# Rework of the kernel's closing phase: how the two accumulators are added to the residual rows, which engine adds them, and the order of the output stores

A Trainium2 kernel in raw Bass, reviewed for correctness before it was run.

## The reference

~~~python
import numpy as np
import jax
import jax.numpy as jnp
def _softmax(x, axis=-1):
    return jax.nn.softmax(x, axis=axis)
def _gelu(x):
    return jax.nn.gelu(x, approximate=True)
def _silu(x):
    return jax.nn.silu(x)
def _sigmoid(x):
    return jax.nn.sigmoid(x)
def _layernorm(x, axis=-1, eps=1e-05):
    m = jnp.mean(x, axis=axis, keepdims=True)
    v = jnp.var(x, axis=axis, keepdims=True)
    return (x - m) / jnp.sqrt(v + eps)
def _scatter_add(tgt, idx, src, axis=0):
    return tgt.at[idx].add(src)
def _segment_sum(src, seg, n):
    return jax.ops.segment_sum(src, seg, n)
kernel_name = 'mk_prb_d1_jaxref_r8_c2b5ee'
def setup_inputs(seed: int=0):
    np.random.seed(seed)
    _w = jnp.asarray
    def _L0_attn_setup():
        import jax, jax.numpy as jnp
        import numpy as np
        D_MODEL = 128
        NUM_HEADS = 16
        DEPTH = D_MODEL // NUM_HEADS
        EPS_LN = 0.001
        EPS_QK = 1e-06
        def _split_heads(t):
            B, L, _ = t.shape
            return t.reshape(B, L, NUM_HEADS, DEPTH).transpose(0, 2, 1, 3)
        def _forward(x, Wq, bq, Wk, bk, Wv, bv, Wq2, bq2, Wk2, bk2, Wv2, bv2, Wo, bo, gamma, beta):
            B, L, _ = x.shape
            q = x @ Wq + bq
            k = x @ Wk + bk
            v = x @ Wv + bv
            q = _split_heads(q @ Wq2 + bq2)
            k = _split_heads(k @ Wk2 + bk2)
            v = _split_heads(v @ Wv2 + bv2)
            q = jax.nn.elu(q) + 1.0
            k = jax.nn.elu(k) + 1.0
            S = jnp.einsum('bhld,bhle->bhde', k, q)
            out = jnp.einsum('bhmd,bhde->bhme', v, S)
            qks = jnp.einsum('bhld,bhld->bhl', q, k) + EPS_QK
            out = out / qks[..., None]
            out = out.transpose(0, 2, 1, 3).reshape(B, L, D_MODEL)
            out = out @ Wo + bo
            y = x + out
            mu = jnp.mean(y, axis=-1, keepdims=True)
            var = jnp.var(y, axis=-1, keepdims=True)
            return gamma * (y - mu) * jax.lax.rsqrt(var + EPS_LN) + beta
        key = jax.random.key(seed)
        ks = jax.random.split(key, 16)
        s = 1.0 / np.sqrt(D_MODEL)
        def W(k):
            return jax.random.normal(k, (D_MODEL, D_MODEL), jnp.float32) * s
        def b(k):
            return jnp.zeros((D_MODEL,), jnp.float32)
        return {'x': jax.random.normal(ks[0], (4, 512, D_MODEL), jnp.float32), 'Wq': W(ks[1]), 'bq': b(ks[1]), 'Wk': W(ks[2]), 'bk': b(ks[2]), 'Wv': W(ks[3]), 'bv': b(ks[3]), 'Wq2': W(ks[4]), 'bq2': b(ks[4]), 'Wk2': W(ks[5]), 'bk2': b(ks[5]), 'Wv2': W(ks[6]), 'bv2': b(ks[6]), 'Wo': W(ks[7]), 'bo': b(ks[7]), 'gamma': jnp.ones((D_MODEL,), jnp.float32), 'beta': jnp.zeros((D_MODEL,), jnp.float32)}
    _L0_attn_in = _L0_attn_setup()
    def _L0_ffn_setup():
        import jax, jax.numpy as jnp
        import numpy as np
        TOPK = 8
        NUM_EXPERTS = 64
        FFN = 384
        CAPACITY = 160
        def _swiglu(x, w1, w2):
            h = x @ w1.T
            x1, x2 = jnp.split(h, 2, axis=-1)
            return x1 * jax.nn.silu(x2) @ w2.T
        key = jax.random.key(seed)
        ks = jax.random.split(key, 6)
        B, S, H = (1, 64, 128)
        scale = 0.02
        return {'hidden_states': jax.random.normal(ks[0], (B, S, H), jnp.float32), 'wg': jax.random.normal(ks[1], (NUM_EXPERTS, H), jnp.float32) * scale, 'shared_w1': jax.random.normal(ks[2], (2 * FFN, H), jnp.float32) * scale, 'shared_w2': jax.random.normal(ks[3], (H, FFN), jnp.float32) * scale, 'expert_w1': jax.random.normal(ks[4], (NUM_EXPERTS, 2 * FFN, H), jnp.float32) * scale, 'expert_w2': jax.random.normal(ks[5], (NUM_EXPERTS, H, FFN), jnp.float32) * scale}
    _L0_ffn_in = _L0_ffn_setup()
    _d = {'L0_attn_x': _L0_attn_in['x'], 'L0_attn_Wq': _L0_attn_in['Wq'], 'L0_attn_bq': _L0_attn_in['bq'], 'L0_attn_Wk': _L0_attn_in['Wk'], 'L0_attn_bk': _L0_attn_in['bk'], 'L0_attn_Wv': _L0_attn_in['Wv'], 'L0_attn_bv': _L0_attn_in['bv'], 'L0_attn_Wq2': _L0_attn_in['Wq2'], 'L0_attn_bq2': _L0_attn_in['bq2'], 'L0_attn_Wk2': _L0_attn_in['Wk2'], 'L0_attn_bk2': _L0_attn_in['bk2'], 'L0_attn_Wv2': _L0_attn_in['Wv2'], 'L0_attn_bv2': _L0_attn_in['bv2'], 'L0_attn_Wo': _L0_attn_in['Wo'], 'L0_attn_bo': _L0_attn_in['bo'], 'L0_attn_gamma': _L0_attn_in['gamma'], 'L0_attn_beta': _L0_attn_in['beta'], 'L0_ffn_wg': _L0_ffn_in['wg'], 'L0_ffn_shared_w1': _L0_ffn_in['shared_w1'], 'L0_ffn_shared_w2': _L0_ffn_in['shared_w2'], 'L0_ffn_expert_w1': _L0_ffn_in['expert_w1'], 'L0_ffn_expert_w2': _L0_ffn_in['expert_w2']}
    _x0 = _d['L0_attn_x']
    _d['L0_attn_x'] = jax.random.normal(jax.random.fold_in(jax.random.key(seed), 1), (16, 256, 128), dtype=_x0.dtype)
    del _x0
    return _d
def reference(L0_attn_x, L0_attn_Wq, L0_attn_bq, L0_attn_Wk, L0_attn_bk, L0_attn_Wv, L0_attn_bv, L0_attn_Wq2, L0_attn_bq2, L0_attn_Wk2, L0_attn_bk2, L0_attn_Wv2, L0_attn_bv2, L0_attn_Wo, L0_attn_bo, L0_attn_gamma, L0_attn_beta, L0_ffn_wg, L0_ffn_shared_w1, L0_ffn_shared_w2, L0_ffn_expert_w1, L0_ffn_expert_w2):
    def _L0_attn_ref(x, Wq, bq, Wk, bk, Wv, bv, Wq2, bq2, Wk2, bk2, Wv2, bv2, Wo, bo, gamma, beta):
        import jax, jax.numpy as jnp
        import numpy as np
        D_MODEL = 128
        NUM_HEADS = 16
        DEPTH = D_MODEL // NUM_HEADS
        EPS_LN = 0.001
        EPS_QK = 1e-06
        def _split_heads(t):
            B, L, _ = t.shape
            return t.reshape(B, L, NUM_HEADS, DEPTH).transpose(0, 2, 1, 3)
        def _forward(x, Wq, bq, Wk, bk, Wv, bv, Wq2, bq2, Wk2, bk2, Wv2, bv2, Wo, bo, gamma, beta):
            B, L, _ = x.shape
            q = x @ Wq + bq
            k = x @ Wk + bk
            v = x @ Wv + bv
            q = _split_heads(q @ Wq2 + bq2)
            k = _split_heads(k @ Wk2 + bk2)
            v = _split_heads(v @ Wv2 + bv2)
            q = jax.nn.elu(q) + 1.0
            k = jax.nn.elu(k) + 1.0
            S = jnp.einsum('bhld,bhle->bhde', k, q)
            out = jnp.einsum('bhmd,bhde->bhme', v, S)
            qks = jnp.einsum('bhld,bhld->bhl', q, k) + EPS_QK
            out = out / qks[..., None]
            out = out.transpose(0, 2, 1, 3).reshape(B, L, D_MODEL)
            out = out @ Wo + bo
            y = x + out
            mu = jnp.mean(y, axis=-1, keepdims=True)
            var = jnp.var(y, axis=-1, keepdims=True)
            return gamma * (y - mu) * jax.lax.rsqrt(var + EPS_LN) + beta
        return _forward(x, Wq, bq, Wk, bk, Wv, bv, Wq2, bq2, Wk2, bk2, Wv2, bv2, Wo, bo, gamma, beta)
    def _L0_ffn_ref(hidden_states, wg, shared_w1, shared_w2, expert_w1, expert_w2):
        import jax, jax.numpy as jnp
        import numpy as np
        TOPK = 8
        NUM_EXPERTS = 64
        FFN = 384
        CAPACITY = 160
        def _swiglu(x, w1, w2):
            h = x @ w1.T
            x1, x2 = jnp.split(h, 2, axis=-1)
            return x1 * jax.nn.silu(x2) @ w2.T
        B, S, H = hidden_states.shape
        T = B * S
        x = hidden_states.reshape(T, H)
        shared_out = _swiglu(x, shared_w1, shared_w2)
        logits = x.astype(jnp.float32) @ wg.T
        gates = jax.nn.softmax(logits, axis=-1)
        w_topk, idx_topk = jax.lax.top_k(gates, TOPK)
        denom = jnp.maximum(w_topk.sum(-1, keepdims=True), jnp.finfo(jnp.float32).eps)
        w_topk = w_topk / denom
        A = T * TOPK
        flat_e = idx_topk.reshape(A)
        flat_w = w_topk.reshape(A)
        flat_t = jnp.repeat(jnp.arange(T), TOPK)
        order = jnp.argsort(flat_e)
        se, st, sw = (flat_e[order], flat_t[order], flat_w[order])
        counts = jnp.zeros(NUM_EXPERTS, jnp.int32).at[flat_e].add(1)
        starts = jnp.cumsum(counts) - counts
        rank = jnp.arange(A) - starts[se]
        valid = rank < CAPACITY
        buf = jnp.zeros((NUM_EXPERTS, CAPACITY, H), x.dtype).at[se, rank].set(x[st], mode='drop')
        h = jnp.einsum('ech,efh->ecf', buf, expert_w1)
        x1, x2 = jnp.split(h, 2, axis=-1)
        out = jnp.einsum('ecf,ehf->ech', x1 * jax.nn.silu(x2), expert_w2)
        y = out[se, jnp.clip(rank, 0, CAPACITY - 1)]
        y = jnp.where(valid[:, None], y * sw[:, None].astype(y.dtype), 0.0)
        combined = jnp.zeros((T, H), x.dtype).at[st].add(y)
        return (shared_out + combined).reshape(B, S, H)
    x = L0_attn_x
    xn = _layernorm(x, axis=-1)
    x = x + _L0_attn_ref(xn, L0_attn_Wq, L0_attn_bq, L0_attn_Wk, L0_attn_bk, L0_attn_Wv, L0_attn_bv, L0_attn_Wq2, L0_attn_bq2, L0_attn_Wk2, L0_attn_bk2, L0_attn_Wv2, L0_attn_bv2, L0_attn_Wo, L0_attn_bo, L0_attn_gamma, L0_attn_beta) + _L0_ffn_ref(xn, L0_ffn_wg, L0_ffn_shared_w1, L0_ffn_shared_w2, L0_ffn_expert_w1, L0_ffn_expert_w2)
    return x
_drawn_inputs = setup_inputs
def setup_inputs(seed=0):
    import zlib
    import numpy as np
    out = dict(_drawn_inputs(seed))
    spreads = {'L0_attn_bq': (0.0, 0.8),
     'L0_attn_bk': (0.0, 0.752),
     'L0_attn_bv': (0.0, 0.57),
     'L0_attn_bq2': (0.0, 0.8),
     'L0_attn_bk2': (0.0, 0.8),
     'L0_attn_bv2': (0.0, 0.421),
     'L0_attn_bo': (0.0, 2.0),
     'L0_attn_gamma': (1.0, 0.2),
     'L0_attn_beta': (0.0, 0.655)}
    factors = {'L0_ffn_wg': 8.0,
     'L0_ffn_shared_w1': 8.0,
     'L0_ffn_shared_w2': 8.0,
     'L0_ffn_expert_w1': 8.0,
     'L0_ffn_expert_w2': 8.0}
    for name, (base, spread) in spreads.items():
        noise = np.random.default_rng([zlib.crc32(name.encode()), seed]).standard_normal(out[name].shape)
        drawn = base * np.exp(spread * noise) if base else spread * noise
        out[name] = jnp.asarray(drawn.astype(out[name].dtype))
    for name, factor in factors.items():
        out[name] = (out[name] * factor).astype(out[name].dtype)
    return out
~~~

## The kernel before

This version passed the check below.

Parts that the change does not touch are left out, as marked.

~~~python
import concourse.bass as bass
from concourse import mybir
from contextlib import ExitStack
def at_least(engine, semaphore, count):
    if count > 0:
        engine.wait_ge(semaphore, count)
def block_kernel(nc, x, weights_d, vectors_d, shared_w, expert_w, const_d, out):
    fp32, fp16, bf16, i32 = mybir.dt.float32, mybir.dt.float16, mybir.dt.bfloat16, mybir.dt.int32
    ALU, ACT, AX = mybir.AluOpType, mybir.ActivationFunctionType, mybir.AxisListType
    P = 128
    B, L, D = x.shape
    T = B * L
    NT = T // P
    TB = L // P
    E = expert_w.shape[0]
    M = 4
    NG = E // M
    CAP, TOPK = 160, 8
    REST = CAP - P
    FC = expert_w.shape[2] // P // 3
    ROW = D + E
    H, DH = 16, D // 16
    EPS_LN, EPS_ATT, EPS_QK = 1e-5, 1e-3, 1e-6
    LOW = -3.0e38
    BEHIND = 21
    RB = 4
    NR = NT // RB
    HALF = NT // 2
    WARM = 18
    ROUTED, EARLY, LATE = 4, 8, 10
    assert NG == B and M * NT == P and P + REST == CAP
    unit = {g: EARLY + g for g in range(NG - 3)}
    unit[NG - 1] = EARLY + NG - 3
    assert EARLY + len(unit) + LATE == NT
    pieces = [(0, 8), (8, 16), (16, 24), (24, 28), (28, 32)]
    gated = pieces[:3] + [(24, 32)]
# ... lines 37 to 40 left out
    ups += [('s', unit[NG - 1])]
    ups += [('s', s) for s in range(NT - LATE, NT)]
    up_at = {u: n for n, u in enumerate(ups)}
    downs = [('s', s) for s in range(ROUTED)] + [('fold',), ('fold bias',)] + [('s', s) for s in range(ROUTED, EARLY)]
    for g in range(NG):
        downs += [('e', g - 1, 3)] * (g > 0)
        downs += [('e', g, 0), ('e', g, 1), ('e', g, 2)]
        downs += [('e', g, 3)] * (g == NG - 1) + [('s', unit.get(g))] * (g in unit)
    downs += [('s', s) for s in range(NT - LATE, NT)]
    down_at = {u: n for n, u in enumerate(downs)}
    x_uses = [('rows', r) for r in range(NR)] + [('table', 0), ('table', 1), ('first', 0), ('second', 0)]
    a_uses = [('counts', r) for r in range(NR)] + [('table', 0), ('table', 1)]
    q_uses = [('logits', r) for r in range(NR)]
    v_uses = [('first counts',)]
    for g in range(NG):
        x_uses += [('pair', g)] + [('table', 2)] * (g == 0) + [('table', g + 3)] * (g + 3 < NG) + [('first', g + 1)] * (g + 1 < NG)
        a_uses += [('rest', g - 1), ('sum', g - 1)] * (g > 0) + [('table', 2)] * (g == 0) + [('same', g)] + [('table', g + 3)] * (g + 3 < NG)
        q_uses += [('qk', g)] * (g > 0) + [('out', g), ('project', g)]
        v_uses += [('values', g), ('kq', g), ('out T', g)]
    a_uses += [('rest', NG - 1), ('sum', NG - 1)]
    x_at, a_at, q_at, v_at = ({u: n for n, u in enumerate(uses)} for uses in (x_uses, a_uses, q_uses, v_uses))
    scatters = [(0, 0), (0, 1), (0, 2)]
    for g in range(1, NG):
        scatters += [(g - 1, 3), (g, 0), (g - 1, M), (g, 1), (g, 2)]
    scatters += [(NG - 1, 3), (NG - 1, M)]
    adds_to = {u: max(n, 1) % 2 for n, u in enumerate(scatters)}
    def of_pool(t):
        return t >= 2 * RB and t % RB == RB - 1
    def normalised(end):
        pools = sum(of_pool(t) for t in range(end))
        return end - pools, pools
    QUAD = 4
    ctx = ExitStack()
    with ctx:
        def sb(name, shape, dt=fp32):
            return ctx.enter_context(nc.sbuf_tensor(name, shape, dt))
        def sem(name):
            return ctx.enter_context(nc.semaphore(name))
        def dram(name, shape, dt=fp32):
            return nc.dram_tensor(name, shape, dt, kind="Internal").ap()
        xng = dram("xng", [T + P, ROW])
        cum_d = dram("cum_d", [E, NT, P], fp16)
        acc = [dram(f"acc{k}", [T + P, D]) for k in range(2)]
        cpack = sb("cpack", [P, const_d.shape[1]])
        k = 0
        def const(width):
            nonlocal k
            k += width
            return cpack[:, k - width:k]
        ident, upper_f, before_f = const(P), const(P), const(P)
# ... lines 91 to 111 left out
        shw = sb("shw", [P, 9 * P])
        x_sb = sb("x_sb", [P, NT, D])
        xn = sb("xn", [P, NT, D])
        xT = sb("xT", [P, NT * P])
# ... lines 116 to 131 left out
        thr, cnt = (sb(n, [P, M + 1]) for n in ("thr", "cnt"))
        unused = sb("unused", [P, NR + 2])
        le = sb("le", [P, M + 1, P], fp16)
        nar = sb("nar", [P, P + 2 * (M + 1)])
# ... lines 136 to 143 left out
        with ExitStack() as routing:
            diag = routing.enter_context(nc.sbuf_tensor("diag", [P, NT * (P + 1)], bf16))
            step = routing.enter_context(nc.sbuf_tensor("step", [P, NT, M, NT], bf16))
# ... lines 147 to 159 left out
        bank = [ctx.enter_context(nc.psum_tensor(f"bank{i}", [P, 512], fp32)) for i in range(8)]
        Y, X, A, AQ, AV = bank[3:8]
        s_const, s_w, s_vec, s_shw = sem("const_in"), sem("weights_in"), sem("vectors_in"), sem("shared_in")
        s_ident, s_wg = sem("ident_in"), sem("gate_weights_in")
        x_in = [sem(f"x_in{r}") for r in range(NR)]
        x_first = sem("x_in_first_half")
        acc_set, pad_set, xn_out = [sem(f"acc_set{i}") for i in range(2)], sem("pad_set"), [sem(f"xn_out{r}") for r in range(NR)]
        gw_out = sem("gates_out")
        cum_out = [sem(f"cum_out{r}") for r in range(NR)]
        cumB_in, cumB_clear = [sem(f"counts_in{k}") for k in range(3)], sem("counts_cleared")
        w_in = [[sem(f"expert_up{p}_{m}") for m in range(M)] for p in range(2)]
        wd_in = [[sem(f"expert_down{p}_{m}") for m in range(M)] for p in range(2)]
        g_in = [[sem(f"gathered{p}_{m}") for m in range(M + 1)] for p in range(2)]
        s_sc = [sem(f"scattered{m}") for m in range(M + 1)]
        acc_in = [[sem(f"acc_in{k}_{h}") for h in range(M)] for k in range(2)]
        out_sem = sem("out_done")
        half_set, zeros_set, betas_set, ones_set, cast_done, step_set, diag_set = (sem(n) for n in
            ("half_set", "zeros_set", "betas_set", "ones_set", "cast_done", "step_set", "diag_zeroed"))
# ... lines 178 to 180 left out
        top_ready, left_ready, mask_ready = sem("top_ready"), sem("left_ready"), sem("mask_ready")
        topm_ready, lgm_ready, etop_ready, ex_ready, tsum_ready, wt_ready, gw_ready = (sem(n) for n in
            ("topm_ready", "logits_less_max", "exp_top_ready", "exp_ready", "tsum_ready", "wt_ready", "gw_ready"))
        diag_ready, bounds_done, within_full, cum0_done, qk0_full, qk0_done = (sem(n) for n in
            ("diag_ready", "bounds_done", "first_within_full", "cum0_done", "first_qk_full", "first_qk_done"))
        jb_done, hot_step, table_step, cnt_step, idx_ready = (sem(n) for n in
            ("jb_done", "hot_step", "table_step", "positions_counted", "idx_ready"))
        small_done, v_ready = sem("small_copied"), sem("rest_tokens")
        x_full, x_done, a_full, a_done, q_full, q_done, v_full, v_done, y_full, y_done = (sem(n) for n in
            ("x_full", "x_done", "a_full", "a_done", "q_full", "q_done", "v_full", "v_done", "y_full", "y_done"))
        h2_full, h1_full, si_done, ac_done = sem("h2_full"), sem("h1_full"), sem("silu_done"), sem("act_done")
        xr_done, wr_step, wrest_done = sem("rest_rows_copied"), sem("wrest_step"), sem("wrest_done")
        vrep_ready, dup_step, idxr_ready = sem("vrep_ready"), sem("dup_step"), sem("idx_rest_ready")
        eu_ready, f_ready, qk_ready, qks_step, rq_ready = (sem(n) for n in
            ("eu_ready", "f_ready", "qk_product", "qks_step", "rq_ready"))
        y_stat, y_aggr, var2_ready, rstd2_ready, yg_ready, res_done = (sem(n) for n in
            ("y_stat", "y_aggr", "var2_ready", "rstd2_ready", "yg_ready", "res_done"))
        std2_ready, last_ready = sem("std2_ready"), sem("last_rstd2_ready")
        sum_done, both_done, fin_done = sem("first_added"), sem("accumulators_added"), sem("fin_done")
        block = ctx.enter_context(nc.Block())
        xr = x.rearrange("b (j p) d -> p (b j) d", p=P)
        xng_x = xng[0:T, 0:D].rearrange("(p n) d -> p n d", n=NT)
        xng_g = xng[0:T, D:ROW].rearrange("(p n) d -> p n d", n=NT)
        acc_n = [a[0:T, :].rearrange("(p n) d -> p n d", n=NT) for a in acc]
        out_n = out[0:T, :].rearrange("(n p) d -> p n d", p=P)
        def tiles(r):
            return slice(RB * r, RB * r + RB)
        def wait_normalised(engine, end):
            by_act, by_pool = normalised(end)
            engine.wait_ge(xn_ready, by_act)
            at_least(engine, xp_ready, by_pool)
        def h_view(n, which, width):
            return bank[(2 * n + 2 - which) % 3][:, 0:FC * width].rearrange("p (c n) -> p c n", c=FC)
        N_ACC = -(-((T + P) * D // P) // 1024)
        NA = NT // M
        def acc_back(k, r):
            h = RB * r // NA
            return ew[k][h][:, 0:NA * D].rearrange("p (n d) -> p n d", d=D)[:, RB * r - NA * h:RB * r - NA * h + RB, :]
        @block.sync
        def _(sp):
            def x_block(r):
                first = RB // 2 if r == 0 else 0
                sp.dma_start(x_sb[:, RB * r + first:RB * r + RB, :], xr[:, RB * r + first:RB * r + RB, :]).then_inc(x_in[r], 16)
            def up_weights(g, m):
                sp.dma_start(ew[g % 2][m][:, 0:6 * P], expert_w[M * g + m, :, 0:6 * P]).then_inc(w_in[g % 2][m], 16)
            def down_weights(g, m):
                sp.dma_start(ew[g % 2][m][:, 6 * P:], expert_w[M * g + m, :, 6 * P:]).then_inc(wd_in[g % 2][m], 16)
            sp.dma_start(x_sb[:, 0:RB // 2, :], xr[:, 0:RB // 2, :]).then_inc(x_first, 16)
            x_block(0)
            sp.dma_start(cpack[:, 0:P], const_d[:, 0:P]).then_inc(s_ident, 16)
# ... lines 231 to 245 left out
            def fill(i, k):
                flat = acc[i].rearrange("(p r) d -> p (r d)", p=P)
                n = min(1024, flat.shape[1] - k)
                sp.dma_start(flat[:, k:k + n], (betas, zeros)[i][:, 0:n]).then_inc(acc_set[i], 16)
            def counts_in(q):
# ... lines 251 to 255 left out
            def cum_store(r):
                sp.wait_ge(a_done, a_at['counts', r] + 1)
                sp.dma_start(cum_d[:, tiles(r), :], cum[:, r % 4, :, :]).then_inc(cum_out[r], 16)
            def gates_store(h):
                sp.wait_ge(gw_ready, h + 1)
                n = slice(*gated[h])
                sp.dma_start(xng_g[:, n, :], lg[:, n, :]).then_inc(gw_out, 16)
            for r in range(NR):
                wait_normalised(sp, RB * (r + 1))
                sp.dma_start(xng_x[:, tiles(r), :], xn[:, tiles(r), :]).then_inc(xn_out[r], 16)
                if r == 2:
                    sp.wait_ge(zeros_set, 1)
# ... lines 268 to 273 left out
            for h in range(len(gated)):
                gates_store(h)
            cum_store(NR - 1)
            sp.wait_ge(cumB_clear, 16)
            for r in range(NR):
                sp.wait_ge(cum_out[r], 16)
            for q in range(1, 3):
                counts_in(q)
            sp.wait_ge(betas_set, 1)
            for k in range(0, 1024 * N_ACC, 1024):
                sp.wait_ge(h1_full, up_at['e', 0, min(k // 1024, 2)] + 1)
                fill(0, k)
                if k == 0:
                    counts_in(3)
            for g in range(NG - 1):
# ... lines 289 to 297 left out
                sp.wait_ge(h1_full, up_at['e', g, 2] + 1)
                up_weights(g + 1, 2)
                sp.wait_ge(y_full, down_at['e', g, 1] + 1)
                down_weights(g + 1, 1)
                sp.wait_ge(h1_full, up_at['s', unit[g]] + 1 if g in unit else up_at['e', g, 2] + 1)
                up_weights(g + 1, 3)
                sp.wait_ge(h1_full, up_at['e', g, 3] + 1)
                down_weights(g + 1, 2)
                sp.wait_ge(y_full, down_at['e', g, 2] + 1)
                down_weights(g + 1, 3)
            def acc_landed(k):
                sp.wait_ge(a_full, a_at['rest', NG - 2 + k] + 1)
                for g, m in [u for u in scatters if adds_to[u] == k][-M - 1:]:
                    sp.wait_ge(s_sc[m], 16 * (g + 1))
            def acc_load(k, h):
                n = slice(NA * h, NA * h + NA)
                sp.dma_start(ew[k][h][:, 0:NA * D].rearrange("p (n d) -> p n d", d=D), acc_n[k][:, n, :]).then_inc(acc_in[k][h], 16)
            acc_landed(0)
            for h in range(M):
                acc_load(0, h)
            acc_landed(1)
            for h in range(M):
                acc_load(1, h)
            for k in range(0, NR, 2):
                sp.wait_ge(fin_done, k + 1)
                sp.dma_start(out_n[:, tiles(k), :], x_sb[:, tiles(k), :]).then_inc(out_sem, 16)
            sp.wait_ge(y_done, down_at['s', NT - 1] + 1)
            sp.dma_start(out_n[:, NT - 1:NT, :], x_sb[:, NT - 1:NT, :]).then_inc(out_sem, 16)
            sp.wait_ge(out_sem, 16 * (NR + 1))
        @block.gpsimd
        def _(pool):
            pool.memset(half[:, :], -0.5).then_inc(half_set, 1)
            pool.memset(step[:, :, :, :].rearrange("p i m j -> p (i m j)").bitcast(fp32), 1.0 + 127 / 2 ** 16).then_inc(step_set, 1)
            pool.memset(mask[:, 0, :], 0.0).then_inc(step_set, 1)
            def rstd_of(n, k):
                pool.wait_ge(var_ready, 2 * k + 2)
                pool.tensor_tensor(rstd[:, n], var[:, n], half[:, 0:n.stop - n.start], ALU.pow).then_inc(rstd_ready, 1)
                pool.wait_ge(rstd_ready, k + 1)
                pool.tensor_tensor(nb[:, n], negm[:, n], rstd[:, n], ALU.mult).then_inc(nb_ready, 1)
            def row_rstd(r):
                rstd_of(tiles(r), r + 1)
            def normalise(r):
                t = RB * r + RB - 1
                pool.wait_ge(nb_ready, r + 2)
                pool.tensor_scalar(xn[:, t, :], x_sb[:, t, :], rstd[:, t:t + 1], nb[:, t:t + 1], ALU.mult, ALU.add).then_inc(xp_ready, 1)
            def clear(k):
                n = NT * (P + 1) // 3
                pool.memset(diag[:, n * k:n * k + n].bitcast(fp32), 0.0).then_inc(diag_set, 1)
            def gates(h):
                n = slice(*gated[h])
                w = n.stop - n.start
                pool.wait_ge(ex_ready, h + 1 + (h == 3))
                pool.wait_ge(wt_ready, h + 1)
                pool.tensor_tensor(lg[:, n, :], lg[:, n, :], wt[:, n].unsqueeze(2).to_broadcast([P, w, E]), ALU.mult).then_inc(gw_ready, 1)
            def less_max(k):
                n = slice(*pieces[k])
                w = n.stop - n.start
                pool.wait_ge(left_ready, n.stop)
# ... lines 356 to 362 left out
            def offset(a):
                n = slice(TB * a, TB * a + TB)
                pool.wait_ge(s_vec, 16)
                pool.wait_ge(xn_out[(TB * a + TB - 1) // RB], 16)
                pool.wait_ge(x_full, x_at['rows', (TB * a + TB - 1) // RB] + 1)
                pool.tensor_tensor(xn[:, n, :], xn[:, n, :], bo_b.unsqueeze(1).to_broadcast([P, TB, D]), ALU.add).then_inc(xb_ready, 1)
            pool.wait_ge(half_set, 1)
            rstd_of(slice(0, RB // 2), 0)
            rstd_of(slice(RB // 2, RB), 1)
            row_rstd(1)
            row_rstd(2)
# ... lines 374 to 411 left out
            offset(1)
            for r in range(NR):
                pool.wait_ge(xn_out[r], 16)
            pool.wait_ge(gw_out, 16 * len(gated))
            pool.wait_ge(pad_set, 16)
            def gather(g, m):
# ... lines 418 to 423 left out
                elif g > 1:
                    pool.wait_ge(y_done, down_at['e', g - 2, m] + 1)
                pool.indirect_dma_start(out=gath[:, p, m, :], out_offset=None, in_=xng,
                                        in_offset=bass.IndirectOffsetOnAxis(ap=idx_g[:, g % 5, m:m + 1], axis=0)
                                        ).then_inc(g_in[p][m], 16)
            def scatter(g, m):
# ... lines 430 to 435 left out
                if m < M:
                    pool.wait_ge(y_done, down_at['e', g, m] + 1)
                    src, idx = ys[:, m, :], idx_g[:, g % 5, m:m + 1]
                else:
# ... lines 440 to 458 left out
                if g > 0:
                    scatter(g - 1, M)
                scatter(g, 1)
                if g + 2 < NG:
                    gather(g + 2, 1)
                scatter(g, 2)
                if g + 2 < NG:
                    gather(g + 2, 2)
            for m in (3, M):
                scatter(NG - 1, m)
            n = slice(TB * (B - 1), TB * B)
            pool.wait_ge(var2_ready, B)
            pool.tensor_tensor(rstd2[:, n], var2[:, n], half[:, 0:TB], ALU.pow).then_inc(last_ready, 1)
            for r in range(4):
                pool.wait_ge(acc_in[0][RB * r // NA], 16)
                pool.wait_ge(res_done, RB * (r + 1))
                pool.wait_ge(y_done, down_at['s', RB * r + RB - 1] + 1)
                pool.tensor_tensor(x_sb[:, tiles(r), :], x_sb[:, tiles(r), :], acc_back(0, r), ALU.add).then_inc(sum_done, 1)
            for r in range(4, NR):
                pool.wait_ge(acc_in[0][RB * r // NA], 16)
                pool.wait_ge(acc_in[1][RB * r // NA], 16)
                pool.tensor_tensor(acc_back(0, r), acc_back(0, r), acc_back(1, r), ALU.add).then_inc(both_done, 1)
        @block.scalar
        def _(act):
            def load_silu():
                act.activation(scrap[:, 0:1], half[:, 0:1], ACT.Silu)
            def load_exp():
                act.activation(scrap[:, 1:2], half[:, 0:1], ACT.Exp)
            def normalise(r):
                for t in range(RB * r, RB * r + RB - of_pool(RB * r + RB - 1)):
                    act.wait_ge(nb_ready, r + 1 + (t >= RB // 2))
                    act.activation(xn[:, t, :], x_sb[:, t, :], ACT.Identity, scale=rstd[:, t:t + 1], bias=nb[:, t:t + 1]).then_inc(xn_ready, 1)
            def rows_copy(r):
                act.wait_ge(x_full, x_at['rows', r] + 1)
                act.activation(xT[:, r * RB * P:(r + 1) * RB * P], X[:, :], ACT.Copy).then_inc(x_done, 1)
            def logits_copy(r):
                act.wait_ge(q_full, q_at['logits', r] + 1)
                act.activation(lg[:, tiles(r), :].rearrange("p j e -> p (j e)"), AQ[:, 0:RB * E], ACT.Copy).then_inc(q_done, 1)
            def cum_copy(r):
                act.wait_ge(a_full, a_at['counts', r] + 1)
# ... lines 499 to 506 left out
            def exps(k):
                n = slice(*pieces[k])
                act.wait_ge(topm_ready, k + 1)
                act.activation(topm[:, n, :], topm[:, n, :], ACT.Exp).then_inc(etop_ready, 1)
# ... lines 511 to 532 left out
            def y_copy(g, m):
                act.wait_ge(y_full, down_at['e', g, m] + 1)
                at_least(act, s_sc[m], 16 * g)
                act.activation(ys[:, m, :], Y[:, 0:P], ACT.Copy,
                               scale=gath[:, g % 2, m, D + M * g + m:D + M * g + m + 1]).then_inc(y_done, 1)
            def rest_copy(g):
                act.wait_ge(wrest_done, g + 1)
# ... lines 540 to 562 left out
            def attention_std(k):
                end = min(QUAD * (k + 1), B - 1)
                n = slice(QUAD * TB * k, TB * end)
                act.wait_ge(var2_ready, end)
# ... lines 567 to 572 left out
            for r in range(NR):
# ... lines 574 to 581 left out
                else:
                    cum_copy(r - 1)
                if r + 1 < NR:
                    rows_copy(r + 1)
                if r + 2 < NR:
                    normalise(r + 2)
                if r == 4:
                    act.wait_ge(y_full, down_at['fold',] + 1)
                    act.activation(wqkv[:, :], Y[:, 0:3 * D], ACT.Copy).then_inc(y_done, 1)
                if r == 4:
                    exps(0)
# ... lines 593 to 604 left out
            act.activation(cum0[:, :], bank[1][:, 0:P], ACT.Copy).then_inc(cum0_done, 1)
            cum_copy(NR - 1)
            silu(('s', 4))
            values_copy(0)
# ... lines 609 to 640 left out
                    y_copy(g, 2)
                if g in unit:
                    silu(('s', unit[g]))
                if g + 3 < NG:
                    narrow_copy(g + 3)
                if g < NG - 1:
                    silu(('e', g, 3))
                    out_copy(g + 1)
                    y_copy(g, 2)
                    first_copy(g + 1)
                if g in (3, 7, 11, 14):
                    attention_std(g // QUAD)
                    load_silu()
            y_copy(NG - 1, 3)
            rest_copy(NG - 1)
            sum_copy(NG - 1)
            for s in range(NT - LATE, NT):
                silu(('s', s))
            for k in range(1, NR, 2):
                n = slice(RB * k, min(RB * k + RB, NT - 1))
                act.wait_ge(fin_done, k + 1)
                act.dma_start(out_n[:, n, :], x_sb[:, n, :]).then_inc(out_sem, 16)
        @block.vector
        def _(dve):
            dve.memset(ones[:, :], 1.0).then_inc(ones_set, 1)
            def statistics_of(n):
                for t in range(n.start, n.stop):
                    dve.bn_stats(st[:, t, :], x_sb[:, t, :]).then_inc(stat_d, 1)
                dve.wait_ge(stat_d, n.stop)
                for t in range(n.start, n.stop):
                    dve.bn_aggr(mv[:, t, :], st[:, t, :]).then_inc(aggr_d, 1)
                dve.wait_ge(aggr_d, n.stop)
                dve.tensor_scalar(var[:, n], mv[:, n, 1], EPS_LN, None, ALU.add).then_inc(var_ready, 1)
                dve.tensor_scalar(negm[:, n], mv[:, n, 0], -1.0, None, ALU.mult).then_inc(var_ready, 1)
            def statistics(r):
                dve.wait_ge(x_in[r], 16)
                statistics_of(tiles(r))
            def shared_mul(s):
                n = up_at['s', s]
                dve.wait_ge(si_done, n + 1)
                dve.wait_ge(h1_full, n + 1)
                if s > 1:
                    dve.wait_ge(y_full, down_at['s', s - 2] + 1)
                dve.tensor_tensor(acs[:, s % 2, :, :], si[:, n % 2, :, 0:P], h_view(n, 1, P), ALU.mult).then_inc(ac_done, 1)
            def expert_mul(g, m):
                n = up_at['e', g, m]
                dve.wait_ge(si_done, n + 1)
                dve.wait_ge(h1_full, n + 1)
                if g > 1:
                    dve.wait_ge(a_full, a_at['rest', g - 2] + 1)
                dve.tensor_tensor(ac[:, g % 2, m, :, :], si[:, n % 2, :, :], h_view(n, 1, CAP), ALU.mult).then_inc(ac_done, 1)
            def shared_add(s):
                dve.wait_ge(y_full, down_at['s', s] + 1)
                wait_normalised(dve, s + 1)
                if s >= BEHIND:
                    dve.wait_ge(res_done, s + 1)
                if s == NT - 1:
                    dve.wait_ge(fin_done, NR)
                where = X if s >= NT - LATE and s % 2 == 1 else Y
                dve.tensor_tensor(x_sb[:, s, :], x_sb[:, s, :], where[:, 0:P], ALU.add).then_inc(y_done, 1)
            def shared_add4(s):
                dve.wait_ge(y_full, down_at['s', s + RB - 1] + 1)
                wait_normalised(dve, s + RB)
                n = slice(s, s + RB)
                dve.tensor_tensor(x_sb[:, n, :], x_sb[:, n, :], Y[:, :].rearrange("p (j d) -> p j d", d=D), ALU.add).then_inc(y_done, RB)
            def largest(r):
                dve.wait_ge(q_done, q_at['logits', r] + 1)
                for t in range(RB * r, RB * r + RB):
                    dve.max(top[:, t, :], lg[:, t, :]).then_inc(top_ready, 1)
            def chosen(r):
                dve.wait_ge(top_ready, RB * (r + 1))
                for j in range(RB):
                    dve.match_replace(left[:, j, :], top[:, RB * r + j, :], lg[:, RB * r + j, :], LOW).then_inc(left_ready, 1)
                dve.wait_ge(left_ready, RB * (r + 1))
                dve.tensor_scalar(mask[:, RB * r + 1:RB * r + RB + 1, :].rearrange("p n e -> p (n e)"), left[:, :, :].rearrange("p n e -> p (n e)"),
                                  LOW / 3, None, ALU.is_lt, ALU.add, accum_out=unused[:, r:r + 1]).then_inc(mask_ready, 1)
            def diagonal(first, end):
                dve.wait_ge(mask_ready, end // RB)
                dve.wait_ge(diag_set, 3)
                dve.tensor_scalar(diag[:, :].rearrange("p (n k) -> p n k", k=P + 1)[:, first:end, 0:P].rearrange("p n (m j) -> p n m j", m=M)[:, :, :, 0],
                                  mask[:, first + 1:end + 1, 0:M], 1.0, None, ALU.mult, ALU.add, accum_out=unused[:, NR + 1:NR + 2]).then_inc(diag_ready, 1)
            def weights_of(h):
                n = slice(*gated[h])
                dve.wait_ge(etop_ready, h + 1 + (h == 3))
                dve.tensor_reduce(tsum[:, n], topm[:, n, :], AX.X, ALU.add).then_inc(tsum_ready, 1)
                dve.wait_ge(tsum_ready, h + 1)
                dve.reciprocal(wt[:, n], tsum[:, n]).then_inc(wt_ready, 1)
            def fold_bias():
                dve.wait_ge(y_full, down_at['fold bias',] + 1)
                dve.wait_ge(s_vec, 16)
                dve.scalar_tensor_tensor(bqk1[:, :], Y[:, 0:2 * D], 1.0, vpack[:, 0:2 * D], ALU.add, ALU.add).then_inc(fold_done, 1)
                dve.tensor_tensor(bvc[:, :], Y[:, 2 * D:2 * D + 1], bcol[:, 3:4], ALU.add).then_inc(y_done, 1)
            def own_counts():
                dve.wait_ge(v_full, v_at['first counts',] + 1)
# ... lines 735 to 738 left out
            def table_hot(q):
                if q > 0:
                    dve.wait_ge(x_full, x_at['table', q - 1] + 1)
                else:
                    dve.wait_ge(bounds_done, 1)
                    dve.wait_ge(brep_done, 1)
                dve.tensor_scalar(ge[:, :], slot[:, :], base[:, q:q + 1], None, ALU.is_ge, ALU.add, accum_out=unused[:, NR:NR + 1]).then_inc(hot_step, 1)
                first = 4 + 3 * (q - 1) if q > 0 else 0
                dve.wait_ge(hot_step, first + 1)
# ... lines 748 to 827 left out
            def features(a):
# ... lines 829 to 831 left out
                dve.scalar_tensor_tensor(f[:, :, :].rearrange("p j n -> p (j n)"), eu[:, :, :].rearrange("p j n -> p (j n)"), 1.0,
                                         u1[:, :, :].rearrange("p j n -> p (j n)"), ALU.min, ALU.max).then_inc(f_ready, 1)
            def qk_product(a):
                dve.wait_ge(f_ready, a + 1)
# ... lines 836 to 880 left out
            def finish(a):
# ... lines 882 to 894 left out
                if TB * a < BEHIND:
                    dve.wait_ge(y_done, down_at['s', min(TB * a + TB, BEHIND) - 1] + 1)
                for j in range(TB):
                    t = TB * a + j
                    dve.scalar_tensor_tensor(x_sb[:, t, :], yg[:, j, :], rstd2[:, t:t + 1], x_sb[:, t, :], ALU.mult, ALU.add).then_inc(res_done, 1)
            dve.wait_ge(x_first, 16)
            statistics_of(slice(0, RB // 2))
# ... lines 902 to 927 left out
            table_hot(0)
            shared_mul(4)
            table_compare(0)
            table_tokens(0)
            shared_mul(5)
            features(0)
            shared_mul(6)
            heads(0)
            qk_product(0)
            table_hot(1)
            qk_sum(0)
            qk_inverse(0)
            shared_mul(7)
            attention_scale(0)
            table_compare(1)
# ... lines 943 to 945 left out
            for g in range(NG):
# ... lines 947 to 986 left out
                if g in unit:
                    shared_mul(unit[g])
                if a < B and g in unit:
                    attention_scale(a)
                if g == NG - 2:
                    finish(g - QUAD + 1)
                if g + 3 < NG:
                    table_compare(g + 3)
                if g < NG - 1:
                    expert_mul(g, 3)
                if g + 3 < NG:
                    table_tokens(g + 3)
                if a < B:
                    attention_y(a)
                if g == NG - 1:
                    finish(NG - 3)
                if g in unit:
                    shared_add(unit[g])
                if g == 0:
                    attention_stats(0)
                if a < B:
                    attention_stats(a)
            def add_second(r):
                dve.wait_ge(acc_in[1][RB * r // NA], 16)
                dve.wait_ge(sum_done, r + 1)
                dve.tensor_tensor(x_sb[:, tiles(r), :], x_sb[:, tiles(r), :], acc_back(1, r), ALU.add).then_inc(fin_done, 1)
            def add_both(r):
                dve.wait_ge(both_done, r - 3)
                dve.wait_ge(res_done, RB * (r + 1))
                dve.wait_ge(y_done, down_at['s', min(RB * r + RB, NT - 1) - 1] + 1)
                dve.tensor_tensor(x_sb[:, tiles(r), :], x_sb[:, tiles(r), :], acc_back(0, r), ALU.add).then_inc(fin_done, 1)
            finish(NG - 2)
            for s in range(NT - LATE, 28):
                shared_mul(s)
                if s == 24:
                    finish(NG - 1)
                shared_add(s)
            shared_mul(28)
            add_second(0)
            add_second(1)
            shared_add(28)
            shared_mul(29)
            add_second(2)
            add_second(3)
            shared_mul(30)
            add_both(4)
            shared_add(29)
            shared_mul(31)
            add_both(5)
            shared_add(30)
            add_both(6)
            add_both(7)
            shared_add(31)
        @block.tensor
        def _(pe):
            def rows_up(r):
                at_least(pe, x_done, x_at['rows', r])
                for j in range(RB):
                    if r == 0 or j == 0:
                        wait_normalised(pe, j + 1 if r == 0 else RB * (r + 1))
                    last = pe.transpose(X[:, j * P:(j + 1) * P], xn[:, RB * r + j, :], ident)
                last.then_inc(x_full, 1)
            def logits(r):
                pe.wait_ge(x_done, x_at['rows', r] + 1)
                if r == 0:
                    pe.wait_ge(s_wg, 16)
                at_least(pe, q_done, q_at['logits', r])
                for j in range(RB):
                    t = RB * r + j
                    last = pe.matmul(AQ[:, j * E:(j + 1) * E], xT[:, t * P:(t + 1) * P], wg_s[:, :], start=True, stop=True)
# ... lines 1057 to 1065 left out
            def first_counts(r):
# ... lines 1067 to 1069 left out
                for n in range(RB * r, RB * r + RB):
# ... lines 1071 to 1073 left out
                    within = pe.matmul(bank[1][:, 0:P], diag[:, P * n:P * n + P], upper[:, :], start=first, stop=end)
                if r == NR - 1:
                    counted.then_inc(v_full, 1)
                    within.then_inc(within_full, 1)
            def fold_weights():
                pe.wait_ge(y_done, down_at['fold',])
                pe.matmul(Y[:, 0:D], wqT_s, w2_s[:, 0, :], start=True, stop=True)
                pe.matmul(Y[:, D:2 * D], wkT_s, w2_s[:, 1, :], start=True, stop=True)
                pe.matmul(Y[:, 2 * D:3 * D], wvT_s, w2_s[:, 2, :], start=True, stop=True).then_inc(y_full, 1)
            def fold_bias():
                pe.wait_ge(brep_done, 4)
                pe.wait_ge(y_done, down_at['fold bias',])
                for k in range(2):
                    pe.matmul(Y[:, k * D:(k + 1) * D], brep[:, k, :], w2_s[:, k, :], start=True, stop=True)
# ... lines 1088 to 1101 left out
            def shared_down(s):
                early, late = s < EARLY, s >= NT - LATE
                k = s % RB if early else 0
                where = X if late and s % 2 == 1 else Y
                pe.wait_ge(ac_done, up_at['s', s] + 1)
                if s == NT - LATE + 1:
                    pe.wait_ge(x_done, x_at['pair', NG - 1] + 1)
                at_least(pe, y_done, down_at['s', s - k] if early else down_at['s', s] - (s > NT - LATE))
                for c in range(FC):
                    last = pe.matmul(where[:, k * P:(k + 1) * P], acs[:, s % 2, c, :], shw[:, (2 * FC + c) * P:(2 * FC + c + 1) * P],
# ... lines 1112 to 1169 left out
            def down(g, m):
                pe.wait_ge(ac_done, up_at['e', g, m] + 1)
                pe.wait_ge(y_done, down_at['e', g, m])
                pe.wait_ge(wd_in[g % 2][m], 16 * (g // 2) + 16)
                for c in range(FC):
# ... lines 1175 to 1193 left out
            def queries_keys(a):
                if a == 0:
                    pe.wait_ge(y_done, down_at['fold',] + 1)
                    pe.wait_ge(ac_done, ROUTED)
                else:
# ... lines 1199 to 1347 left out
def kernel(**inputs):
# ... lines 1349 to 1353 left out
    P, M = 128, 4
    x = a['L0_attn_x']
    B, L, D = x.shape
    NT = B * L // P
# ... lines 1358 to 1390 left out
    for n, v in arrays.items():
        v = _np.ascontiguousarray(v)
        given[f"in_{n}"] = v
        args.append(nc.dram_tensor(f"in_{n}", v.shape, _mybir.dt.from_np(v.dtype), kind="ExternalInput").ap())
    args.append(nc.dram_tensor("out_0", (B * L + P, D), _mybir.dt.float32, kind="ExternalOutput").ap())
# ... lines 1396 to 1399 left out
~~~

## The change

The change shortens the tail of the kernel. The accumulator halves for the upper rows are loaded first. The Vector engine adds both accumulators to row groups 4 to 7 between the last shared-expert tiles, and GpSimd finishes groups 2 and 3 by itself instead of pre-summing the accumulators. A tuple `finals` records the order in which the Vector engine completes its groups. The stores on SP and ACT follow that order, so that only little work remains after the last matmul.

~~~diff
--- before.py
+++ after.py
@@ -68,8 +68,9 @@
         return t >= 2 * RB and t % RB == RB - 1
     def normalised(end):
         pools = sum(of_pool(t) for t in range(end))
         return end - pools, pools
+    finals = (4, 5, 6, 7, 0, 1)
     QUAD = 4
     ctx = ExitStack()
     with ctx:
         def sb(name, shape, dt=fp32):
@@ -195,9 +196,9 @@
             ("eu_ready", "f_ready", "qk_product", "qks_step", "rq_ready"))
         y_stat, y_aggr, var2_ready, rstd2_ready, yg_ready, res_done = (sem(n) for n in
             ("y_stat", "y_aggr", "var2_ready", "rstd2_ready", "yg_ready", "res_done"))
         std2_ready, last_ready = sem("std2_ready"), sem("last_rstd2_ready")
-        sum_done, both_done, fin_done = sem("first_added"), sem("accumulators_added"), sem("fin_done")
+        sum_done, first_done, fin_done, fin_pool = sem("first_added_by_pool"), sem("first_added"), sem("fin_done"), sem("fin_by_pool")
         block = ctx.enter_context(nc.Block())
         xr = x.rearrange("b (j p) d -> p (b j) d", p=P)
         xng_x = xng[0:T, 0:D].rearrange("(p n) d -> p n d", n=NT)
         xng_g = xng[0:T, D:ROW].rearrange("(p n) d -> p n d", n=NT)
@@ -312,16 +313,18 @@
             def acc_load(k, h):
                 n = slice(NA * h, NA * h + NA)
                 sp.dma_start(ew[k][h][:, 0:NA * D].rearrange("p (n d) -> p n d", d=D), acc_n[k][:, n, :]).then_inc(acc_in[k][h], 16)
             acc_landed(0)
-            for h in range(M):
+            for h in (2, 3, 0, 1):
                 acc_load(0, h)
             acc_landed(1)
-            for h in range(M):
+            for h in (2, 3, 0, 1):
                 acc_load(1, h)
-            for k in range(0, NR, 2):
-                sp.wait_ge(fin_done, k + 1)
-                sp.dma_start(out_n[:, tiles(k), :], x_sb[:, tiles(k), :]).then_inc(out_sem, 16)
+            for r in (4, 6, 0):
+                sp.wait_ge(fin_done, finals.index(r) + 1)
+                sp.dma_start(out_n[:, tiles(r), :], x_sb[:, tiles(r), :]).then_inc(out_sem, 16)
+            sp.wait_ge(fin_pool, 2)
+            sp.dma_start(out_n[:, tiles(3), :], x_sb[:, tiles(3), :]).then_inc(out_sem, 16)
             sp.wait_ge(y_done, down_at['s', NT - 1] + 1)
             sp.dma_start(out_n[:, NT - 1:NT, :], x_sb[:, NT - 1:NT, :]).then_inc(out_sem, 16)
             sp.wait_ge(out_sem, 16 * (NR + 1))
         @block.gpsimd
@@ -473,12 +476,12 @@
                 pool.wait_ge(acc_in[0][RB * r // NA], 16)
                 pool.wait_ge(res_done, RB * (r + 1))
                 pool.wait_ge(y_done, down_at['s', RB * r + RB - 1] + 1)
                 pool.tensor_tensor(x_sb[:, tiles(r), :], x_sb[:, tiles(r), :], acc_back(0, r), ALU.add).then_inc(sum_done, 1)
-            for r in range(4, NR):
-                pool.wait_ge(acc_in[0][RB * r // NA], 16)
+            for r in (2, 3):
                 pool.wait_ge(acc_in[1][RB * r // NA], 16)
-                pool.tensor_tensor(acc_back(0, r), acc_back(0, r), acc_back(1, r), ALU.add).then_inc(both_done, 1)
+                pool.wait_ge(sum_done, r + 1)
+                pool.tensor_tensor(x_sb[:, tiles(r), :], x_sb[:, tiles(r), :], acc_back(1, r), ALU.add).then_inc(fin_pool, 1)
         @block.scalar
         def _(act):
             def load_silu():
                 act.activation(scrap[:, 0:1], half[:, 0:1], ACT.Silu)
@@ -655,12 +658,17 @@
             rest_copy(NG - 1)
             sum_copy(NG - 1)
             for s in range(NT - LATE, NT):
                 silu(('s', s))
-            for k in range(1, NR, 2):
-                n = slice(RB * k, min(RB * k + RB, NT - 1))
-                act.wait_ge(fin_done, k + 1)
-                act.dma_start(out_n[:, n, :], x_sb[:, n, :]).then_inc(out_sem, 16)
+            act.wait_ge(fin_done, finals.index(5) + 1)
+            act.dma_start(out_n[:, tiles(5), :], x_sb[:, tiles(5), :]).then_inc(out_sem, 16)
+            act.wait_ge(fin_pool, 1)
+            act.dma_start(out_n[:, tiles(2), :], x_sb[:, tiles(2), :]).then_inc(out_sem, 16)
+            act.wait_ge(fin_done, finals.index(7) + 1)
+            act.wait_ge(y_done, down_at['s', NT - 2] + 1)
+            act.dma_start(out_n[:, NT - RB:NT - 1, :], x_sb[:, NT - RB:NT - 1, :]).then_inc(out_sem, 16)
+            act.wait_ge(fin_done, finals.index(1) + 1)
+            act.dma_start(out_n[:, tiles(1), :], x_sb[:, tiles(1), :]).then_inc(out_sem, 16)
         @block.vector
         def _(dve):
             dve.memset(ones[:, :], 1.0).then_inc(ones_set, 1)
             def statistics_of(n):
@@ -688,15 +696,18 @@
                 dve.wait_ge(h1_full, n + 1)
                 if g > 1:
                     dve.wait_ge(a_full, a_at['rest', g - 2] + 1)
                 dve.tensor_tensor(ac[:, g % 2, m, :, :], si[:, n % 2, :, :], h_view(n, 1, CAP), ALU.mult).then_inc(ac_done, 1)
+            first_by, second_by = 27, 29
             def shared_add(s):
                 dve.wait_ge(y_full, down_at['s', s] + 1)
                 wait_normalised(dve, s + 1)
                 if s >= BEHIND:
                     dve.wait_ge(res_done, s + 1)
-                if s == NT - 1:
-                    dve.wait_ge(fin_done, NR)
+                if s >= first_by:
+                    dve.wait_ge(first_done, s // RB - 3)
+                if s >= second_by:
+                    dve.wait_ge(fin_done, finals.index(7) + 1)
                 where = X if s >= NT - LATE and s % 2 == 1 else Y
                 dve.tensor_tensor(x_sb[:, s, :], x_sb[:, s, :], where[:, 0:P], ALU.add).then_inc(y_done, 1)
             def shared_add4(s):
                 dve.wait_ge(y_full, down_at['s', s + RB - 1] + 1)
@@ -1005,38 +1016,50 @@
                 if g == 0:
                     attention_stats(0)
                 if a < B:
                     attention_stats(a)
-            def add_second(r):
+            def add_first(r, added):
+                dve.wait_ge(acc_in[0][RB * r // NA], 16)
+                dve.wait_ge(res_done, RB * (r + 1))
+                dve.wait_ge(y_done, down_at['s', added] + 1)
+                dve.tensor_tensor(x_sb[:, tiles(r), :], x_sb[:, tiles(r), :], acc_back(0, r), ALU.add).then_inc(first_done, 1)
+            def add_second(r, added):
                 dve.wait_ge(acc_in[1][RB * r // NA], 16)
-                dve.wait_ge(sum_done, r + 1)
+                if r < 4:
+                    dve.wait_ge(sum_done, r + 1)
+                else:
+                    dve.wait_ge(first_done, r - 3)
+                dve.wait_ge(y_done, down_at['s', added] + 1)
                 dve.tensor_tensor(x_sb[:, tiles(r), :], x_sb[:, tiles(r), :], acc_back(1, r), ALU.add).then_inc(fin_done, 1)
-            def add_both(r):
-                dve.wait_ge(both_done, r - 3)
-                dve.wait_ge(res_done, RB * (r + 1))
-                dve.wait_ge(y_done, down_at['s', min(RB * r + RB, NT - 1) - 1] + 1)
-                dve.tensor_tensor(x_sb[:, tiles(r), :], x_sb[:, tiles(r), :], acc_back(0, r), ALU.add).then_inc(fin_done, 1)
             finish(NG - 2)
-            for s in range(NT - LATE, 28):
+            for s in range(NT - LATE, 25):
                 shared_mul(s)
                 if s == 24:
                     finish(NG - 1)
                 shared_add(s)
+            shared_mul(25)
+            add_first(4, 24)
+            shared_add(25)
+            shared_mul(26)
+            add_first(5, 25)
+            add_first(6, 25)
+            shared_add(26)
+            shared_mul(27)
+            add_first(7, 26)
+            shared_add(27)
             shared_mul(28)
-            add_second(0)
-            add_second(1)
+            add_second(4, 27)
+            add_second(5, 27)
             shared_add(28)
             shared_mul(29)
-            add_second(2)
-            add_second(3)
+            add_second(6, 28)
+            add_second(7, 28)
             shared_mul(30)
-            add_both(4)
+            add_second(0, 28)
+            shared_mul(31)
             shared_add(29)
-            shared_mul(31)
-            add_both(5)
             shared_add(30)
-            add_both(6)
-            add_both(7)
+            add_second(1, 30)
             shared_add(31)
         @block.tensor
         def _(pe):
             def rows_up(r):
~~~

## The check

The check is the build for the chip, then a run in the instruction-level simulator with its race detector on. The run must end, and the outputs must be finite and agree with the reference within bounds. The ways it can end:

A. it passes
B. a data race: two accesses to the same memory (SBUF, PSUM or DRAM) that nothing orders, a PSUM bank conflict among them
C. a semaphore race: a wait that different increments can meet, or an increment or clear that is not ordered with a wait and can change what the wait sees
D. deadlock or hang: instructions wait on each other for ever, whether the build finds the cycle, the simulator stops, or the run times out
E. NaN or inf turns up in an output or on the way
F. wrong values: finite, but they differ from the reference by more than the check allows
G. a read of memory that was never written or still holds another tile's data, or an access out of bounds
H. the build refuses the kernel: no space, an operand or instruction that the hardware rules do not allow, or a check of the builder such as low-precision accumulation
I. the chip stops the program with an error

## The review, before the run

**Store counts.**
- The DVE calls `add_second` in the order 4, 5, 6, 7, 0, 1, which matches `finals`. So `fin_done` reads 1 to 6 in that order, and every `finals.index(r) + 1` wait is right.
- SP issues five stores (4, 6, 0, 3, tile 31). ACT issues four (5, 2, tiles 28–30, 1). The nine match `out_sem, 16 * (NR + 1)`.
- `fin_pool` is 1 after group 2 and 2 after group 3, as the stores assume.
- The store of tiles 28–30 waits for `fin_done` 4 and for `y_done` of tile 30. The store of tile 31 waits for `y_done` of tile 31. Both are safe.

**Accumulator loads.** The order (2, 3, 0, 1) changes only which semaphore fires first. Each `acc_in[k][h]` has one increment. `acc_landed(k)` still frees `ew[k]` before any load into it. `acc_back(0, r)` is no longer written by GpSimd, so that hazard is gone.

**GpSimd.** The second add for groups 2 and 3 waits for `sum_done, r + 1`, its own earlier add. The DVE no longer touches those rows. `add_second(0)` and `add_second(1)` wait for `sum_done` 1 and 2. Safe.

**Deadlock.** `shared_mul(31)` now precedes `shared_add(29)`. It needs down 29 finished, and of the adds that needs only `shared_add(27)`. Down 30 needs `shared_add(28)`. Both adds are already issued. The accumulator loads depend on scatters that need nothing from the DVE tail. No cycle found.

**Vector engine over `x_sb`.** This needs most care, because several read-modify-writes now hit the same rows on one engine. The kernel never relies on DVE program order for a dependent read. `statistics_of` waits for `stat_d`, `chosen` for `top_ready` and `left_ready`, `shared_add` for `res_done`. The old final add waited for `fin_done, NR`, a semaphore that only the DVE raised. The Trainium skill's VectorE page says that the pipeline drain does not make a same-engine read-after-write safe.

Pairs over `x_sb`:
- `add_first(4, 24)`, `add_first(5, 25)`, `add_first(7, 26)`: the needed `res_done` and `y_done` waits are there.
- `add_first(6, 25)` writes tiles 24–27. Earlier adds 24 and 25 are covered by the `y_done` wait.
- `shared_add(26)` is the next DVE instruction. It reads and writes tile 26, inside that range.
- `shared_add(27)`: 27 // 4 − 3 = 3, so it waits for `first_done` 3. Safe.
- `shared_add(28)`: waits for `first_done` 4. Safe.
- `add_second(4..7)`: wait for `first_done` 1..4 and for `y_done` of tile 27 or 28. Safe.
- `shared_add(29..31)`: wait for `fin_done` 4, after `add_second(7)`. Safe.

**The doubtful pair in full.** The guard is `if s >= first_by:` with `first_by, second_by = 27, 29`, so s = 26 skips it. The remaining waits of `shared_add(26)`:
- `y_full` for down 26. PE raises it after `ac_done` from `shared_mul(26)`, issued before `add_first(5)`, and after `y_done` down_at − 1, that is `shared_add(24)`.
- `wait_normalised(dve, 27)`, met long before.
- `res_done` ≥ 27, raised by `finish`, issued earlier.

None is downstream of `add_first(6, 25)`. Its only signal is `first_done` = 3, and nobody waits for that before tile 26. The read of `x_sb[:, 26, :]` is therefore unordered with the preceding write, and so are the two writes. The threshold should have been 26, since group 6 is first added before `shared_add(26)`.

**Other checks.** Only one semaphore is added on balance. Shapes, dtypes and start partitions are unchanged in kind. The changed addition order only moves rounding.

Least trust: the `first_by` threshold, at tile 26.

Chances: A 6%, B 89%, C 1%, D 1%, E 0.5%, F 1%, G 0.5%, H 0.5%, I 0.5%.

Forecast: B

## The result

The version failed with a data race.

~~~text
RaceCondition: Single-core race (core 0)
READ(x_sb) without proper synchronization with prior op WRITE(x_sb) which is DVE instruction #897, but this READ is only synchronized with DVE instructions through #895.
Prior Instruction I-4429 : DVE TensorTensor wait:S[y_done]>=92 out=[dt.float32@x_sb_set+3072:[[4096, 128], [1, 512]]] in=[dt.float32@x_sb_set+3072:[[4096, 128], [1, 512]], dt.float32@ew0_3_set:[[1152, 128], [1, 512]]] op=AluOpType.add  update:S[first_added]++1
Current Instruction I-4434 : DVE TensorTensor wait:S[res_done]>=27 out=[dt.float32@x_sb_set+3328:[[4096, 128], [1, 128]]] in=[dt.float32@x_sb_set+3328:[[4096, 128], [1, 128]], dt.float32@bank3_set:[[512, 128], [1, 128]]] op=AluOpType.add  update:S[y_done]++1
~~~

## The repair

A later version passed the same check. Against the failing version:

~~~diff
--- before.py
+++ after.py
@@ -691,19 +691,19 @@
                     dve.wait_ge(y_full, down_at['s', s - 2] + 1)
                 dve.tensor_tensor(acs[:, s % 2, :, :], si[:, n % 2, :, 0:P], h_view(n, 1, P), ALU.mult).then_inc(ac_done, 1)
             def expert_mul(g, m):
                 n = up_at['e', g, m]
                 dve.wait_ge(si_done, n + 1)
                 dve.wait_ge(h1_full, n + 1)
                 if g > 1:
                     dve.wait_ge(a_full, a_at['rest', g - 2] + 1)
                 dve.tensor_tensor(ac[:, g % 2, m, :, :], si[:, n % 2, :, :], h_view(n, 1, CAP), ALU.mult).then_inc(ac_done, 1)
-            first_by, second_by = 27, 29
+            first_by, second_by = 26, 29
             def shared_add(s):
                 dve.wait_ge(y_full, down_at['s', s] + 1)
                 wait_normalised(dve, s + 1)
                 if s >= BEHIND:
                     dve.wait_ge(res_done, s + 1)
                 if s >= first_by:
                     dve.wait_ge(first_done, s // RB - 3)
                 if s >= second_by:
                     dve.wait_ge(fin_done, finals.index(7) + 1)
~~~

## Why

**The fault.** In `shared_add`, the guard `if s >= first_by:` uses `first_by, second_by = 27, 29`. Tile 26 therefore skips the wait on `first_done`. The DVE tail issues these calls in this order:

~~~python
shared_mul(26)
add_first(5, 25)
add_first(6, 25)
shared_add(26)
~~~

`add_first(6, 25)` reads and writes `x_sb[:, tiles(6), :]`, which is tiles 24 to 27. `shared_add(26)` then reads and writes tile 26, one of those four. Both are read-modify-writes on the same engine, and no semaphore wait orders the second after the first.

**Matching the message.**
- The prior instruction writes `x_sb` at element 3072 = 24 × 128, for 512 columns, so it covers tiles 24 to 27. It reads `ew0_3`, and 4 × 6 // 8 = 3, so that operand is `acc_back(0, 6)`.
- Its wait is `y_done` ≥ 92. Ten early entries, 64 expert entries and 14 unit tiles put tile 22 at index 88 of `downs`. Tile 25 is then at 91, and `down_at['s', added] + 1` is 92. It updates `first_added`, the name of `first_done`. This is `add_first(6, 25)`.
- The current instruction starts at 3328 = 26 × 128, is 128 columns wide, reads `bank3` (which is `Y`) and waits for `res_done` ≥ 27. This is `shared_add(26)`.

**Why the other waits do not help.** `y_full` for tile 26 follows PE's wait on `ac_done`, which `shared_mul(26)` raises before either `add_first`. PE's own `y_done` wait reaches only `shared_add(24)`. `wait_normalised` and `res_done` were raised by earlier work.

The tool says that the read is ordered through #895 and that the write is #897. If only data operations are numbered, #895 is `shared_mul(26)`, #896 is `add_first(5, 25)` and #897 is `add_first(6, 25)`. That numbering is inferred, but it agrees with the chain through `ac_done` and `y_full`.

**The repair.** The single changed line is `first_by, second_by = 26, 29`. Now s = 26 also executes `dve.wait_ge(first_done, s // RB - 3)`, and 26 // 4 − 3 = 3.

`first_done` is raised only by `add_first`, in the order 4, 5, 6, 7. The value 3 therefore means that the add into group 6 has completed. The increment is attached to that very `tensor_tensor`.

This cures the fault: the read of tile 26 waits for the write it depends on, and the later write to tile 26 is ordered by the same wait. It cannot deadlock, because all three increments come from DVE instructions issued earlier.

No lower threshold is needed. `shared_add(25)` comes after only `add_first(4, 24)`, which touches tiles 16 to 19. `second_by` did not change, and no other line is part of the repair.

**Not settled.** The tool reported the read. It did not separately report the overlap of the two writes to tile 26. No output values of the failing version are shown, so nothing shows whether its result would have been numerically wrong.

## On a chip

Harm is possible but not shown: a stale read of tile 26 would drop the first accumulator's share there. The Trainium skill's VectorE page says that the drain between Vector instructions does not make a same-engine read-after-write safe. Its measured tensor case, however, was stale only in about the last 32 bf16 columns of the write, which by position would be tile 27 here, and nothing shown measures an fp32 add over this range.

## The review in hindsight

The forecast was right, and it named the pair the tool later reported. The deciding step was to take each `shared_add` in the tail, list the group adds issued before it, and compute the guard with real numbers. For s = 27 this gave "27 // 4 − 3 = 3", a met dependency. For s = 26 it showed that `if s >= first_by:` skips the wait.

It then followed each remaining wait of `shared_add(26)` back to its source and found none downstream of `add_first(6, 25)`. It also gave the threshold that the repair uses: "The threshold should have been 26". No real flaw shows in that argument.

## What to carry to other kernels

When an in-place update of a whole group is moved in between per-tile updates of the same rows, list the instructions in issue order and check every overlapping pair, also when both run on one engine. Program order on the Vector engine does not by itself make a dependent read safe: the race detector did not accept it here, and the Trainium skill's VectorE page says the same of read-after-write. Where a wait stands behind a threshold such as `if s >= first_by:`, compute the first trip that comes after a new write to rows which that trip also touches, and compare it with the threshold; check too that no trip waits for an increment issued after it on the same engine, as tile 25 would here with a threshold of 25.
